# A change to a kernel

A Trainium2 kernel in Tile. Each change is traced through the code before it is run; then its result is given, and at the end why.

## The inputs

The reference program's inputs, by name, type and shape:

~~~text
x: float32 [64, 32, 256]
ctx_1024: float32 [64, 257, 256]
mask_Bx1xSxS2_bf0: bool [64, 1, 32, 257]
L0_xattn_q_w: float32 [256, 256]
L0_xattn_q_b: float32 [256]
L0_xattn_k_w: float32 [256, 256]
L0_xattn_k_b: float32 [256]
L0_xattn_v_w: float32 [256, 256]
L0_xattn_v_b: float32 [256]
L0_xattn_o_w: float32 [256, 256]
L0_xattn_o_b: float32 [256]
L0_attn_Wq: float32 [256, 256]
L0_attn_bq: float32 [256]
L0_attn_Wk: float32 [256, 256]
L0_attn_bk: float32 [256]
L0_attn_Wv: float32 [256, 256]
L0_attn_bv: float32 [256]
L0_attn_Wo: float32 [256, 256]
L0_attn_bo: float32 [256]
L0_ffn_weight: float8_e4m3fn [256, 256]
L0_ffn_weight_scale: float32 []
L0_ffn_bias: float32 [256]
L1_xattn_w_q: float32 [256, 256]
L1_xattn_b_q: float32 [256]
L1_xattn_w_k: float32 [256, 256]
L1_xattn_b_k: float32 [256]
L1_xattn_w_v: float32 [256, 256]
L1_xattn_b_v: float32 [256]
L1_xattn_w_o: float32 [256, 256]
L1_xattn_b_o: float32 [256]
L1_attn_gate_w1: float32 [256, 64]
L1_attn_gate_b1: float32 [64]
L1_attn_gate_w2: float32 [64, 32]
L1_attn_gate_b2: float32 [32]
L1_attn_U_w: float32 [256, 32]
L1_attn_V_w: float32 [256, 32]
L1_attn_conv_w: float32 [256, 3]
L1_attn_out_w: float32 [32, 256]
L1_attn_out_b: float32 [256]
L1_ffn_router_w: float32 [256, 8]
L1_ffn_router_b: float32 [8]
L1_ffn_sw1: float32 [256, 512]
L1_ffn_sb1: float32 [512]
L1_ffn_sw2: float32 [512, 256]
L1_ffn_sb2: float32 [256]
L1_ffn_rw1: float32 [8, 256, 512]
L1_ffn_rb1: float32 [8, 512]
L1_ffn_rw2: float32 [8, 512, 256]
L1_ffn_rb2: float32 [8, 256]
~~~

## The kernel

This version passes the check below. Parts that the changes do not touch are left out, as marked.

~~~python
from contextlib import ExitStack
import concourse.bass as bass
import concourse.tile as tile
from concourse import mybir
from concourse._compat import with_exitstack
F32 = mybir.dt.float32
BF16 = mybir.dt.bfloat16
I32 = mybir.dt.int32
U8 = mybir.dt.uint8
AF = mybir.ActivationFunctionType
ALU = mybir.AluOpType
AX = mybir.AxisListType
PSUM = bass.MemoryType.PSUM
P = 128
D = 256
NB, S, SK = 64, 32, 257
H, DH = 16, 16
NG, NT = 4, 4
GT = NT * P
NE, HID = 8, 512
# ... lines 21 to 32 left out
R_XO0, R_AO0, R_FF, R_XO1, R_GO, R_SB2, R_RB = 0, 256, 512, 768, 1024, 1280, 1536
N_ROW = 1544
N_GW1, N_U, N_V, N_RW = 0, 64, 96, 128
N_NARROW = 136
MF = (2 * NB * S) // (2 * P)
MT = MF + NE - 1
MH = 2 * MF + NE - 1
# ... lines 40 to 48 left out
def perceiver_kernel(ctx: ExitStack, tc: tile.TileContext, a: dict, out: bass.AP):
    nc = tc.nc
    const = ctx.enter_context(tc.tile_pool(name="const", bufs=1))
    wpool = ctx.enter_context(tc.tile_pool(name="weights", bufs=2))
    small = ctx.enter_context(tc.tile_pool(name="small", bufs=3))
    ypool = ctx.enter_context(tc.tile_pool(name="y", bufs=2))
    xs = [const.tile([P, NT, D], F32, tag=f"x{g}", name=f"x{g}") for g in range(NG)]
    x_view = a["x"].rearrange("(g t p) d -> g p t d", g=NG, p=P)
# ... lines 57 to 59 left out
    rows = const.tile([P, N_ROW], F32, tag="rows", name="rows")
# ... lines 61 to 64 left out
    def row(at, n=D):
        return rows[:, at : at + n]
# ... lines 67 to 71 left out
    class InOrder:
        def __init__(self, engine):
            self.engine = engine
        def __getattr__(self, name):
            def issue(*args, **kw):
                ins = getattr(self.engine, name)(*args, **kw)
# ... lines 78 to 87 left out
    def norm_steps(g, eng=None, apart=False, ts=range(NT), by_act=False):
# ... lines 89 to 100 left out
        half = small.tile([P, n], I32, tag="half", name="half")
        vector.tensor_scalar(half, ve.bitcast(I32), 1, None, ALU.logical_shift_right)
        r0 = small.tile([P, n], I32, tag="r0", name="r0")
        vector.tensor_scalar(r0, half, -1.0, float(0x5F3759DF), ALU.mult, ALU.add)
        r = r0.bitcast(F32)
        for _ in range(3):
            sq = small.tile([P, n], F32, tag="sq", name="sq", bufs=6)
            rn = small.tile([P, n], F32, tag="rn", name="rn", bufs=6)
            if eng is vector:
# ... lines 110 to 145 left out
    def finish(pieces):
        while True:
            try:
                next(pieces)
            except StopIteration as end:
                return end.value
# ... lines 152 to 160 left out
        def get(shape, name, dt=F32):
            tag = tags[count[0] % len(tags)]
            count[0] += 1
            pool = later_psum[0] if tag in ("b3", "b4") else psum
            return pool.tile(shape, dt, tag=tag, name=name, bufs=1)
        return get
    def transposed(y, bank, yT):
        for pair in range(y.shape[1] // 2):
            ps = bank([P, 2, 2 * P], "psT")
            for c in range(2):
                for i in range(2):
                    turn(
                        ps[:, c, i * P : (i + 1) * P],
                        y[:, 2 * pair + i, c * P : (c + 1) * P],
                        ident,
                    )
            scalar.copy(yT[:, :, pair * 2 * P : (pair + 1) * 2 * P], ps)
        return yT
    def proj(ps, w, rhs):
        for k in range(2):
            mm(ps, lhsT=w(k), rhs=rhs(k), start=(k == 0), stop=(k == 1))
    attention = ExitStack()
    sb = attention.enter_context(tc.tile_pool(name="at", bufs=1))
    psum = attention.enter_context(tc.tile_pool(name="at_p", bufs=1, space=PSUM))
    pair_pool = ExitStack()
    pair_psum = pair_pool.enter_context(tc.tile_pool(name="at_pair", bufs=1, space=PSUM))
    later_psum = []
    vb_places = ("vb0", "vb1", "vb2", "vb3")
    wide = ("f0", "f1", "f2", "f3", "f4", "f5")
    def small_attentions(layers, first_loads, decode, sides, load_layer1, layer1):
        cos, sin = (cst[:, at : at + S] for at in (C_COS, C_SIN))
        cosq, sinq = (cst[:, at : at + S] for at in (C_COSQ, C_SINQ))
        m4r = cst[:, C_M4R : C_M4R + 4]
        NBT = GT // S
        v_rows = nc.dram_tensor("v_rows", (2, NG, GT, D), F32, kind="Internal").ap()
        pa = ring(psum, "b0", "b1", "b2")
        po = ring(psum, "b6", "b7")
        yTs, kvTs = ring(sb, *wide[0:2]), ring(sb, *wide[2:4])
        near_, part_, far_ = (
            ring(sb, "n0", "n1"), ring(sb, "p0", "p1"), ring(sb, "r0", "r1", "r2"),
        )
        sc_, e_, eT_ = ring(sb, "sc0", "sc1"), ring(sb, "e0", "e1", "e2"), ring(sb, "eT0", "eT1")
        qT_, o_, cT_ = ring(sb, "q0", "q1"), ring(sb, "o0", "o1"), ring(sb, "c0", "c1")
        vbs = []
        for i in range(2):
            vbs.append([])
            for half in range(2):
                vb = sb.tile([P, NBT // 2, 4, 4, DH], F32, tag=vb_places[2 * i + half], name="vb")
                vbs[i].append(vb)
        masks = []
        def mask(which):
            at = C_CAUSAL[which]
# ... lines 213 to 226 stand in the diff
            gpsimd.tensor_tensor(xs[g][:, t], xs[g][:, t], row(layer["o_row"]), ALU.add)
        def group(n, kvT):
            layer, g = order[n]
            return dict(layer, n=n, g=g, kvT=kvT)
        def opened(it):
            yT = transposed(it["y"], pa, yTs([P, 2, GT], "yT"))
            it["yT"] = yT
            if not it["from_ctx"]:
                it["kvT"] = yT
        def rotated(it, i, c):
            src, cs, sn = (
                (it["kvT"], cos, sin) if i == 1 else (it["yT"], cosq, sinq)
            )
            place = "kT" if i == 1 else "qT"
            if c == 0:
                it[place] = kT_all if i == 1 else qT_([P, 2, GT], "qT")
            dst = it[place]
            w, v0 = it["w"], it["v0"]
            ps = pa([P, GT], "ps_qk")
            proj(ps, lambda k: w[:, i, k, c * P : (c + 1) * P], lambda k: src[:, k, :])
            def by_place(table):
                return table.rearrange("p (o q) -> p o q", o=1).to_broadcast([P, 16, S])
            def by_seq(tile_):
                return tile_.rearrange("p (b q) -> p b q", q=S)
            bias = vec[:, v0 + 2 * i + c : v0 + 2 * i + c + 1]
            part = part_([P, GT], "part")
            vector.scalar_tensor_tensor(
                by_seq(part), by_seq(ps), bias, by_place(sn), ALU.add, ALU.mult
# ... lines 255 to 261 stand in the diff
                gpsimd.tensor_tensor(by_seq(near), by_seq(near), by_place(cs), ALU.mult)
            else:
                vector.scalar_tensor_tensor(
                    by_seq(near), by_seq(ps), bias, by_place(cs), ALU.add, ALU.mult
                )
            return lambda: gpsimd.tensor_tensor(dst[:, c, :], near, far, ALU.add)
        def spread_keys(it, half, c, part):
            if (c, part) == (0, 0):
                it["kb"][half] = sb.tile(
                    [P, 2, NBT // 2, 4, S], F32, tag=f"kb{half}", name="kb"
                )
            kb, kT = it["kb"][half], it["kT"]
            src = kT[:, c, half * D : (half + 1) * D].rearrange("p (b k) -> p b k", k=S)
            for h in range(2 * part, 2 * part + 2):
                mine = m4r[:, h : h + 1]
                if h != 1:
                    scalar.activation(kb[:, c, :, h, :], src, AF.Copy, scale=mine)
                else:
                    gpsimd.tensor_scalar(
                        kb[:, c, :, h, :], src, mine, 1.0, ALU.mult, ALU.mult
                    )
        def values(it, pair):
            if pair == 0:
                it["v"] = sb.tile([P, NT, D], F32, tag=wide[5], name="v")
            v, kvT, w = it["v"], it["kvT"], it["w"]
            ps_v = pa([P, 2, D], "ps_v")
            for i in range(2):
                t = 2 * pair + i
                proj(
                    ps_v[:, i, :],
                    lambda k: kvT[:, k, t * P : (t + 1) * P],
                    lambda k: w[:, 2, k, :],
                )
            scalar.copy(v[:, 2 * pair : 2 * pair + 2, :], ps_v)
            rows_g = v_rows[it["i"], it["g"]]
            sync.dma_start(
                out=rows_g[pair * D : (pair + 1) * D].rearrange("(t p) d -> p t d", p=P),
                in_=v[:, 2 * pair : 2 * pair + 2, :],
            )
        def blocks(it, half):
            vb = vbs[it["n"] % 2]
            it["vb"] = vb
            rows_h = v_rows[it["i"], it["g"]][half * D : (half + 1) * D].rearrange(
                "(b k) d -> k b d", k=S
            )
            for h in range(4):
                sync.dma_start(
                    out=vb[half][S * h : S * (h + 1), :, h].rearrange("k b g e -> k b (g e)"),
                    in_=rows_h[:, :, 64 * h : 64 * (h + 1)],
                )
        def scores(now, t):
            qT, kb = now["qT"], now["kb"][t // 2]
            pair_bank = pair_psum.tile([P, 2, 512], F32, tag="b34", name="pair_bank")
            for half in range(2):
                rows_h = slice(64 * half, 64 * half + 64)
                for b in range(4):
                    mm(
                        pair_bank[b * S : (b + 1) * S, half, 0:D],
# ... lines 320 to 325 left out
            for c in range(2):
                for b in range(4):
                    for half in range(2):
                        rows_h, at = slice(64 * half, 64 * half + 64), t * P + b * S
                        mm(
                            pair_bank[b * S : (b + 1) * S, half, c * P : (c + 1) * P],
# ... lines 332 to 361 left out
                    tile_s["e"][:, 4 * hg : 4 * hg + 4, :].rearrange("p h k -> p (h k)"),
                    ident,
                )
            eT = eT_([P, 4, P], "eT")
            scalar.copy(eT, ps_t)
            tile_s["eT"] = eT
        def context(tile_s):
            t, eT = tile_s["t"], tile_s["eT"]
            vb = tile_s["now"]["vb"][t // 2]
            ps_o = po([P, 4, 4, DH], "ps_o")
            for hg in range(4):
                for b in range(4):
                    mm(
                        ps_o[b * S : (b + 1) * S, hg],
                        lhsT=eT[:, hg, b * S : (b + 1) * S],
                        rhs=vb[:, 4 * (t % 2) + b, :, hg, :],
                        start=True,
                        stop=True,
                        skip_group_check=True,
                    )
            o = o_([P, H, DH], "o")
            vector.tensor_tensor(
                o,
                ps_o.rearrange("p g h e -> p (g h) e"),
                tile_s["sm"][:, :, None].to_broadcast([P, H, DH]),
                ALU.mult,
            )
            tile_s["o"] = o.rearrange("p h e -> p (h e)")
        def by_feature(tile_s):
            v0 = tile_s["now"]["v0"]
            ps_c = po([P, 2, P], "ps_c")
            for c in range(2):
                turn(ps_c[:, c, :], tile_s["o"][:, c * P : (c + 1) * P], ident)
            cT = cT_([P, 2, P], "cT")
            for c in range(2):
                scalar.activation(
                    cT[:, c, :], ps_c[:, c, :], AF.Identity, bias=vec[:, v0 + 4 + c : v0 + 5 + c]
                )
            tile_s["cT"] = cT
        def project(tile_s):
            now, cT = tile_s["now"], tile_s["cT"]
            ps_p = po([P, D], "ps_p")
            proj(ps_p, lambda k: cT[:, k, :], lambda k: now["w"][:, 3, k, :])
            x = xs[now["g"]][:, tile_s["t"], :]
            vector.tensor_tensor(x, ps_p, x, ALU.add)
        order = [(layer, g) for layer in layers for g in range(NG)]
        last = len(order) - 1
        in_order[0] = all_in_order[0] = True
        shared_bank[0] = pa
        kT_all = sb.tile([P, 2, GT], F32, tag=wide[4], name="kT")
        eye = sb.tile([P, S], BF16, tag="eye", name="eye")
        loads = first_loads()
# ... lines 414 to 423 stand in the diff
        it["kb"] = [None, None]
        adds = [rotated(it, 1, 0)]
        opened(it)
        mask(1)
        vector.tensor_tensor(eye, ident[:, 0:S], ident[:, 64 : 64 + S], ALU.add)
# ... lines 429 to 444 stand in the diff
        after["y"] = finish(steps)
        for half in range(2):
            blocks(it, half)
        now = it
        line = [None] * 5
# ... lines 450 to 468 stand in the diff
                kb_now = None
                if n <= last:
                    if t < 2:
                        kb_now = (now, 1, t)
                    elif after is not None:
                        kb_now = (after, 0, t - 2)
                due, adds = adds, []
                if t == 0:
# ... lines 477 to 519 stand in the diff
                    later_psum.append(
                        attention.enter_context(tc.tile_pool(name="at_late", bufs=1, space=PSUM))
                    )
                if line[2]:
                    context(line[2])
                if line[1]:
# ... lines 526 to 532 stand in the diff
                line = [None] + line[:-1]
            now = after
# ... lines 535 to 540 stand in the diff
        sync.dma_start(out=cst, in_=a["consts"])
        sync.dma_start(out=vec, in_=a["vecs"])
# ... lines 543 to 560 stand in the diff
        scratch = sb.tile([P, 4, D], F32, tag="yT", name="scratch")
        u, neg, e_f, scale = (scratch[:, i, :] for i in range(4))
        bits = scale.bitcast(I32)
        for c in range(2):
            vector.tensor_copy(u, raw[:, c * D : (c + 1) * D])
            vector.tensor_scalar(neg, u, 128.0, None, ALU.is_ge)
            yield
            vector.scalar_tensor_tensor(u, neg, -128.0, u, ALU.mult, ALU.add)
            vector.tensor_copy(bits, u)
            yield
            vector.tensor_scalar(bits, bits, 3, None, ALU.logical_shift_right)
            vector.tensor_copy(e_f, bits)
            yield
            vector.scalar_tensor_tensor(u, e_f, -8.0, u, ALU.mult, ALU.add)
            vector.tensor_scalar(bits, e_f, 1.0, 120.0, ALU.max, ALU.add)
            yield
            vector.tensor_scalar(bits, bits, 23, None, ALU.logical_shift_left)
            vector.tensor_scalar(e_f, e_f, 1.0, None, ALU.min)
            yield
            vector.scalar_tensor_tensor(u, u, 0.125, e_f, ALU.mult, ALU.add)
# ... lines 581 to 587 stand in the diff
        y = yield from norm_steps(g)
        for t in range(NT // 2):
            gpsimd.tensor_tensor(x[:, t], x[:, t], row(R_FF), ALU.add)
        yield
        am = small.tile([P, NT], F32, tag="am", name="am")
        vector.tensor_reduce(am, y, AX.X, ALU.max, apply_absolute_value=True)
        xsc = small.tile([P, NT], F32, tag="xsc", name="xsc")
        vector.tensor_scalar(xsc, am, 1e-12, 1.0 / 448.0, ALU.max, ALU.mult)
        rsc = small.tile([P, NT], F32, tag="rsc", name="rsc")
        vector.reciprocal(rsc, xsc)
        osc = small.tile([P, NT], F32, tag="osc", name="osc")
        vector.tensor_scalar(osc, xsc, vec[:, V_WS : V_WS + 1], None, ALU.mult)
        for t in range(NT // 2, NT):
            gpsimd.tensor_tensor(x[:, t], x[:, t], row(R_FF), ALU.add)
        yield
        for t in range(NT):
            gpsimd.tensor_scalar(
                y[:, t], y[:, t], rsc[:, t : t + 1], 1.0, ALU.mult, ALU.mult
            )
        yield
        qs, qTs = [], []
        def rounded(pair):
            v = y[:, 2 * pair : 2 * pair + 2, :]
            big = sb.tile([P, 2, D], F32, tag="big", name="big")
            vector.tensor_scalar(
                big.bitcast(I32), v.bitcast(I32), 0x7F800000, None, ALU.bitwise_and
            )
            vector.tensor_scalar(big, big, 2.0**-6, 1.5 * 2.0**20, ALU.max, ALU.mult)
            vector.tensor_tensor(v, v, big, ALU.add)
            q = sb.tile([P, 2, D], BF16, tag=f"fq{pair}", name="q")
            vector.tensor_tensor(q, v, big, ALU.subtract)
            qs.append(q)
        def by_feature(pair):
            ps = shared_bank[0]([P, 2, 2 * P], "ps_qT", BF16)
            for c in range(2):
                for i in range(2):
                    turn(ps[:, c, i * P : (i + 1) * P], qs[pair][:, i, c * P : (c + 1) * P], ident_bf)
# ... lines 625 to 631 stand in the diff
                    ps[:, i, :],
                    lambda k: qTs[pair][:, k, i * P : (i + 1) * P],
                    lambda k: w8[:, k, :],
                )
            for i in range(2):
                t = 2 * pair + i
                x = xs[g][:, t, :]
                vector.scalar_tensor_tensor(
                    x, ps[:, i, :], osc[:, t : t + 1], x, ALU.mult, ALU.add
                )
        rounded(0)
        yield
        rounded(1)
        yield
        by_feature(0)
        by_feature(1)
        yield
        outputs(0)
        yield
        outputs(1)
    mixer_yT, hubs = ring(sb, "yT", "q0"), ring(sb, "r0", "r1")
    convs = ring(sb, "big", "cv")
    half_b = const.tile([P, 1], F32, tag="halfb", name="half_b")
    def mixer(g, ts, eng=None, by_act=True):
        n, t0, N = len(ts), ts[0], len(ts) * P
        x = xs[g]
        steps = norm_steps(g, eng, True, ts, by_act)
        next(steps)
        yield
        next(steps)
        yield
        if n > 2:
            next(steps)
            yield
        y = finish(steps)
        for t in ts:
            gpsimd.tensor_tensor(x[:, t], x[:, t], row(R_GO), ALU.add)
        yield
        yT = transposed(y, shared_bank[0], mixer_yT([P, 2, N], "yT"))
        yield
        ps = shared_bank[0]([P, N], "ps_huv")
        proj(ps, lambda k: narrow[:, k, 0:P], lambda k: yT[:, k, :])
        hub = hubs([P, N], "hub")
        scalar.activation(hub[0:64], ps[0:64], AF.Relu, bias=vec[0:64, V_GB1 : V_GB1 + 1])
        sums = sb.tile([P, N], F32, tag="r2", name="sums")
        for i in range(n):
            at = slice(i * P, (i + 1) * P)
            vector.tensor_tensor_scan(
                sums[32:64, at], keep[96:P], ps[96:P, at], 0.0, ALU.mult, ALU.add
            )
        vector.scalar_tensor_tensor(hub[64:96], sums[32:64], 0.5, ps[64:96], ALU.mult, ALU.mult)
        yield
# ... lines 684 to 690 left out
        for c in range(2):
# ... lines 692 to 705 left out
            conv.append(got)
            if n > 2 or c == 1:
                yield
        for pair in range(n // 2):
            ps = shared_bank[0]([P, 2, D], "ps_x")
            for i in range(2):
                at = slice((2 * pair + i) * P, (2 * pair + i + 1) * P)
                for c in range(2):
                    turn(ps[:, i, c * P : (c + 1) * P], conv[c][:, at], ident)
            mine = x[:, t0 + 2 * pair : t0 + 2 * pair + 2, :]
            vector.tensor_tensor(mine, ps, mine, ALU.add)
    nt_all = NG * NT
    y_rows = nc.dram_tensor("y_rows", (NB * S, D), F32, kind="Internal").ap()
# ... lines 719 to 732 left out
    def feature_rows(g):
        i = g // 2
        if ("yT", i) not in yTs:
            yTs["yT", i] = sb.tile([P, 2, 2, GT], F32, tag=vb_places[i], name=f"yT{i}")
        return yTs["yT", i][:, g % 2]
    def normed(g, ts, eng=None, by_act=True):
        n, t0 = len(ts), ts[0]
        x = xs[g]
        steps = norm_steps(g, eng, True, ts, by_act)
        next(steps)
        yield
        next(steps)
        yield
        if n > 2:
            next(steps)
            yield
        y = finish(steps)
        sync.dma_start(
            out=y_rows.rearrange("(g t p) d -> g p t d", g=NG, p=P)[g][:, t0 : t0 + n], in_=y
        )
        for t in ts:
            gpsimd.tensor_tensor(x[:, t], x[:, t], row(R_SB2), ALU.add)
# ... lines 755 to 764 left out
        at = g * NT + t0
# ... lines 766 to 771 left out
    def choose(t0, n):
        def part(name, tag, shape, dt=F32):
            return routed(name, tag, [P, nt_all, *shape], dt)[:, t0 : t0 + n]
        lg, pe = part("lg", "fq1", [NE]), part("pe", "fqT0", [NE])
# ... lines 776 to 786 left out
        left = part("left", "f4", [NE])
        best = [part(f"best{i}", ("f5", "o1")[i], [NE]) for i in range(2)]
# ... lines 789 to 803 left out
        vector.tensor_tensor(part("chosen", "c0", [NE], BF16), *best, ALU.add)
    hid_bank, out_bank = either("b3", "b4"), ring(psum, "b2", "b6")
    hidden_rows = {}
    def shared_hidden(g, c):
        if g not in hidden_rows:
            if g < 2:
                hidden_rows[g] = sb.tile([P, 4, GT], F32, tag=vb_places[2 + g], name="hT")
            else:
                both = sb.tile([P, 2, 4, GT], F32, tag="kb1", name="hT")
                hidden_rows[2], hidden_rows[3] = both[:, 0], both[:, 1]
        ps = hid_bank([P, GT], "ps_sh")
# ... lines 815 to 817 left out
    def shared_outputs(g, t):
# ... lines 819 to 829 left out
        if t % 2 == 1:
            x = xs[g][:, t - 1 : t + 1, :]
            owed.append(lambda: vector.tensor_tensor(x, ps, x, ALU.add))
# ... lines 833 to 837 left out
    hidden_units = iter([(g, c) for g in range(NG) for c in range(4)])
    output_units = iter([(g, t) for g in range(NG) for t in range(NT)])
# ... lines 840 to 845 left out
    def late_pieces():
# ... lines 847 to 849 left out
        last_pieces.append(normed(2, range(4)))
# ... lines 851 to 868 left out
    def cross_attention(loaded):
        nt = NG * NT
# ... lines 871 to 902 left out
        kl = sb.tile([P, 2, NB], F32, tag="kl", name="kl")
        vl = sb.tile([P, 2, NB], F32, tag="vl", name="vl")
        def last_rows(i, dst):
            ps = pkv([P, 2, NB], "ps_l")
# ... lines 907 to 912 left out
            if i == 1:
                bias = vec[:, V_X1K : V_X1K + 2][:, :, None].to_broadcast([P, 2, NB])
# ... lines 915 to 917 left out
        def queries(yT, c, qT):
            ps = pkv([P, GT], "ps_q")
# ... lines 920 to 923 left out
        def by_feature(y):
            return transposed(y, pkv, sb.tile([P, 2, GT], F32, tag="yT", name="yT"))
# ... lines 926 to 970 left out
        def scores(tile_s, b):
# ... lines 972 to 1005 left out
            tile_s["e"].append(e)
            def weights():
                vector.reciprocal(sm, sm)
                gpsimd.tensor_tensor(
                    tile_s["last"][:, b, :], e[:, :, S1], sm, ALU.mult
# ... lines 1011 to 1016 left out
        def spread(tile_s):
            tile_s["spread"] = []
            for j in range(2):
                x = lx_[j]([P, 8, S], "lx")
                gpsimd.tensor_tensor(
                    x,
                    tile_s["last"].rearrange("p b (c j) -> p (b c) j", j=2)[:, :, j : j + 1].to_broadcast([P, 8, S]),
# ... lines 1024 to 1026 left out
                tile_s["spread"].append(x)
# ... lines 1028 to 1050 left out
        def values(tile_s, b):
            ct = tile_s["ct"]
            ps_v = pkv([P, 2, D], "ps_v")
            for kc in range(2):
                proj(
                    ps_v[:, kc, :],
                    lambda k: ct[:, k, b, kc * P : (kc + 1) * P],
                    lambda k: w[:, 2, k, :],
                )
            v = v_([P, 2, D], "v")
            scalar.copy(v, ps_v)
            return v
        def turned(tile_s, b, half, eT):
            e = tile_s["e"][b]
            ps_t = psum.tile([P, 2, 2, P], F32, tag="b5", name="ps_t")
            for i in range(2):
                for kc in range(2):
                    turn(
                        ps_t[:, i, kc, :],
                        e[:, 2 * half + i, kc * P : (kc + 1) * P],
                        ident,
                    )
            eT.append(eT_[half]([P, 2, 2, P], "eT"))
            vector.tensor_copy(eT[half], ps_t)
        def context(tile_s, b, eT, v):
# ... lines 1076 to 1080 left out
            for c in range(2):
                for kc in range(2):
                    for pair in range(4):
                        at, of = 32 * pair, 64 * (pair % 2)
                        mm(
                            ps_o[at : at + 32, c, :, b % 2, :],
                            lhsT=v[:, kc, c * P + at : c * P + at + 32],
                            rhs=eT[c][:, pair // 2, kc, of : of + 64],
# ... lines 1089 to 1118 left out
        fetched.append(fetch_context(1))
# ... lines 1120 to 1127 left out
        qT = qT_([P, 2, GT], "qT")
# ... lines 1129 to 1133 left out
        def side_work(g):
# ... lines 1135 to 1137 left out
            def bias(t):
                gpsimd.tensor_tensor(xs[g][:, t], xs[g][:, t], row(R_XO1), ALU.add)
# ... lines 1140 to 1146 left out
            qT_next[0] = qT_([P, 2, GT], "qT")
# ... lines 1148 to 1152 left out
        done, before = None, None
        weights, own_heads = None, None
        for i in range(nt + 2):
            g, t = divmod(i, NT)
            after = None
            if i < nt:
                if t == 0:
                    side = side_work(g + 1) if g + 1 < NG else last_sides
                now.update(g=g, t=t, e=[], qb=qb_next)
                now["last"] = last_([P, 4, 4], "last")
                if i + 2 < nt:
                    fetched.append(fetch_context(i + 2))
                elif i + 2 == nt:
                    load_shared()
                if i + 1 < nt:
                    after = fetched.pop(0)
# ... lines 1169 to 1175 left out
            for b in range(4 if i <= nt else 0):
                if before is not None:
# ... lines 1178 to 1184 left out
                if done is not None and b == 1:
                    project(done)
                if before is not None:
                    v = values(before, b)
# ... lines 1189 to 1191 left out
                next(side, None)
                if after is not None:
                    if b == 0:
                        last_column(after)
                    if b == 2:
                        mask_rows(after)
                    if t < NT - 1 and b >= 2:
                        qb_next.append(head_blocks(qT_next[0], t + 1, b - 2))
                    if t == NT - 1 and b == 3:
                        qb_next = [head_blocks(qT_next[0], 0, c) for c in range(2)]
                    keys(after, b)
                if now is not None:
                    weights = scores(now, b)
                if before is not None:
# ... lines 1206 to 1210 left out
            done, before, now = before, now, after
# ... lines 1212 to 1215 left out
    lasts = sb.tile([P, 2, NB], F32, tag="lasts", name="lasts")
    def load_layer1():
        w_layer1.append(wpool.tile([P, 4, 2, D], F32, tag="w", name="w_w_l1x"))
# ... lines 1219 to 1228 left out
    def first_sides():
        steps = linear(0)
        yield next(steps)
        yield
        yield next(steps)
        yield next(steps)
        yield next(steps)
        yield next(steps)
        yield
        yield next(steps)
        yield
        yield next(steps)
        yield
        yield next(steps)
        yield next(steps)
        finish(steps)
        yield
        steps = norm_steps(0, apart=True)
        yield next(steps)
        yield next(steps)
        yield
        first_y.append(finish(steps))
        for t in range(NT):
            gpsimd.tensor_tensor(xs[0][:, t], xs[0][:, t], row(R_XO1), ALU.add)
    first_y = []
    layer1 = cross_attention(w_layer1)
    small_attentions(
        [
            {"i": 0, "w": w_cur, "v0": V_L0[0], "from_ctx": True, "o_row": R_XO0},
            {"i": 1, "w": w_next, "v0": V_L0[1], "from_ctx": False, "o_row": R_AO0},
# ... lines 1259 to 1267 left out
    def mixture():
        nt = nt_all
        n2 = 2 * nt
        r_rows = nc.dram_tensor("r_rows", (2 * NB * S + MH * P, D), F32, kind="Internal").ap()
# ... lines 1272 to 1274 left out
        def carved(tag, shape, name, dt=F32, size=256):
# ... lines 1276 to 1282 left out
            part = whole[:, at : at + n]
            if dt is not F32:
                part = part.bitcast(dt)
            if len(shape) == 2:
                part = part.rearrange("p (a b) -> p a b", b=shape[1])
            return part
# ... lines 1289 to 1352 left out
        pos, pw = carved("w8", [n2], "pos"), carved("w8", [n2], "pw")
# ... lines 1354 to 1359 left out
        t_i = carved("w8", [2, NE], "t_i", I32)
# ... lines 1361 to 1363 left out
        fills = carved("w8", [2, NE], "fills")
# ... lines 1365 to 1367 left out
        low = carved("kl", [2 * NE, NE], "low", size=2 * NB)
# ... lines 1369 to 1374 left out
        first = carved("w8", [2, NE], "first")
        vector.tensor_reduce(first.rearrange("p w e -> p (w e)"), low, AX.X, ALU.add)
        past = carved("w8", [NE], "past")
        vector.tensor_tensor(past, first[:, 0], pairs, ALU.add)
        all_pairs = past[:, NE - 1 : NE]
        wider = carved("w8", [1], "wider")
        vector.tensor_scalar(wider, all_pairs, float(MF), None, ALU.max)
        in_turn = carved("w8", [NE], "in_turn")
        vector.tensor_scalar(in_turn, first[:, 1], all_pairs, None, ALU.add)
        alone = carved("w8", [NE], "alone")
        vector.scalar_tensor_tensor(alone, in_turn, wider, in_turn, ALU.min, ALU.add)
        apart = carved("w8", [NE], "apart")
        vector.scalar_tensor_tensor(apart, past, -2.0, alone, ALU.mult, ALU.add)
        full = carved("w8", [NE], "full")
# ... lines 1389 to 1405 left out
        part = carved("lv0", [2, n2], "part")
        vector.tensor_copy(part, part_i)
# ... lines 1408 to 1469 left out
        vector.tensor_tensor(
            in_tile,
            part[:, 0, :, None].to_broadcast([P, n2, MH]),
# ... lines 1473 to 1475 left out
        adds = wide_a[:, n2 * MH :].rearrange("p (k a m) -> p k a m", a=2, m=MH)
        for i in range(2):
            at = T_ROW + 32 * i
            vector.tensor_tensor(
                adds[:, :, i],
# ... lines 1481 to 1487 left out
        for i in range(0, n2, per):
            at = ats([P, per, P], "at", BF16)
            vector.tensor_tensor(
                at,
                part[:, 1, i : i + per, None].to_broadcast([P, per, P]),
# ... lines 1493 to 1495 left out
            for k in range(per):
                mm(
                    ps_i.rearrange("p a m -> p (a m)"),
                    lhsT=at[:, k, :],
                    rhs=adds[:, i + k].rearrange("p a m -> p (a m)"),
# ... lines 1501 to 1514 left out
        vector.tensor_scalar(read_i, read_i, NB * S - 1, None, ALU.bitwise_and)
# ... lines 1516 to 1551 left out
        def outputs(it):
# ... lines 1553 to 1565 left out
            for i in range(n):
# ... lines 1567 to 1576 left out
                written.append(wrote.ins)
# ... lines 1578 to 1616 left out
        r_view = r_rows[: 2 * NB * S].rearrange("(w g t p) d -> g p w t d", w=2, g=NG, p=P)
# ... lines 1618 to 1621 left out
        for g in range(NG):
# ... lines 1623 to 1639 left out
        for g in range(1, NG):
            sum_up(g)
    out_view = out.rearrange("(g t p) d -> g p t d", g=NG, p=P)
    mixture()
    attention.close()
def _constants():
# ... lines 1646 to 1651 left out
    c[:, C_M2 : C_M2 + 2] = p[:, None] % 32 // DH == np.arange(2)
    c[:, C_R : C_R + S] = p[:, None] % S == np.arange(S)
    e = np.arange(NE)
    c[:, C_LT : C_LT + NE * NE] = (e[None, :] < e[:, None]).reshape(-1)
    c[:, C_RANK : C_RANK + NE] = NE - e
    later = np.arange(S)[None, :] > (p % S)[:, None]
    c[:, C_CAUSAL[0] : C_CAUSAL[0] + S] = np.where(later, MASKED, 0.0)
    c[:, C_CAUSAL[1] : C_CAUSAL[1] + S] = np.where(later, -1e9, 0.0)
    freq = (1.0 / 10000.0 ** (np.arange(8) / 8)).astype(np.float32)
    angle = (np.arange(S, dtype=np.float32)[None, :] * freq[:, None]).astype(np.float64)
    cos = np.cos(angle)[p % 8]
    sin = np.sin(angle)[p % 8] * np.where(p % 64 < 32, 1.0, -1.0)[:, None]
    c[:, C_COS : C_COS + S], c[:, C_SIN : C_SIN + S] = cos, sin
    c[:, C_COSQ : C_COSQ + S], c[:, C_SINQ : C_SINQ + S] = cos * DH**-0.5, sin * DH**-0.5
    c[:, C_B4 : C_B4 + 4] = p[:, None] // S == np.arange(4)
    c[:, C_M4R : C_M4R + 4] = p[:, None] % 32 // 8 == np.arange(4)
    return c
def _routing():
    import numpy as np
    p = np.arange(P)
    c = np.zeros((P, N_ROUTE), np.float32)
    c[:, T_BEFORE : T_BEFORE + P] = p[:, None] < p[None, :]
    c[:, T_BEFORE + P : T_BEFORE + 2 * P] = 1.0
    c[:, T_J : T_J + MH] = np.arange(MH)
    c[:, T_Q : T_Q + P] = p
    row = 1 + np.arange(32) * P + p[:, None]
    c[:, T_ROW : T_ROW + 32], c[:, T_ROW + 32 : T_ROW + 64] = row // 64, row % 64
    c[:, T_COL : T_COL + MT] = [2 * j if j < MF else MF + j for j in range(MT)]
    c[:, T_SPARE : T_SPARE + MH] = 2 * NB * S + 1 + np.arange(MH) * P + p[:, None]
    return c
def _layouts(i):
    import numpy as np
    def square(w):
        return np.asarray(w).reshape(-1, P, w.shape[-1]).transpose(1, 0, 2)
    def cols(v):
        return np.asarray(v).reshape(-1, P).T
    def low(v, at=0):
        got = np.zeros((P, 1), np.float32)
        got[at : at + v.shape[0], 0] = v
        return got
    def among(w, rows, r0, cols, c0):
        got = np.zeros((rows, cols), np.float32)
        got[r0 : r0 + w.shape[0], c0 : c0 + w.shape[1]] = w
        return got
    j = np.arange(D)
    head, half, pair = j % P // 64 * 8 + j // P * 4 + j % 32 // 8, j % 64 // 32, j % 8
    by_half, by_pair = head * DH + half * 8 + pair, head * DH + 2 * pair + half
    by_swap = j ^ (j // P * 32)
    by_head = (j % 64 // DH * 4 + j // 64) * DH + j % DH
    q, k, v, o = (i[f"L0_xattn_{n}_w"].T for n in "qkvo")
    q2, k2, v2, o2 = (i[f"L0_attn_W{n}"] for n in "qkvo")
    ct = i["ctx_1024"].reshape(16, 4, SK, 2, P).transpose(0, 4, 3, 1, 2)
# ... lines 1704 to 1710 stand in the diff
        "w_l0x": np.stack([square(m) for m in (q[:, by_half], k[:, by_half], v[:, by_head], o)], 1),
        "w_l0a": np.stack([square(m) for m in (q2[:, by_pair], k2[:, by_pair], v2[:, by_head], o2)], 1),
        "w_l1x": np.stack(
            [
                square(i[f"L1_xattn_w_{n}"].T[:, by_swap if n in "qk" else j]) for n in "qkvo"
            ],
            1,
        ),
        "w_fp8": np.ascontiguousarray(square(i["L0_ffn_weight"].T)).view(np.uint8).reshape(P, 2 * D),
        "narrow": square(
            np.concatenate(
                [i["L1_attn_gate_w1"], i["L1_attn_U_w"], i["L1_attn_V_w"], i["L1_ffn_router_w"]], 1
            )
        ),
        "gate_w2": among(np.asarray(i["L1_attn_gate_w2"]), 64, 0, P, 64),
        "out_w": among(np.asarray(i["L1_attn_out_w"]), 96, 64, D, 0),
        "eb2": np.repeat(np.concatenate([i["L1_ffn_sb2"][None], i["L1_ffn_rb2"]])[:, None], P, 1),
        "route": _routing(),
        "ew1": np.stack(
            [
                np.concatenate([square(m).reshape(P, -1), cols(b)], 1)
                for m, b in zip(
                    (i["L1_ffn_sw1"], *i["L1_ffn_rw1"]), (i["L1_ffn_sb1"], *i["L1_ffn_rb1"])
                )
            ]
        ),
        "ew2": np.stack([square(m) for m in (i["L1_ffn_sw2"], *i["L1_ffn_rw2"])]),
    }
    vecs = []
    for layer, names, order in (
        ("L0_xattn", ("q_b", "k_b", "v_b"), by_half),
        ("L0_attn", ("bq", "bk", "bv"), by_pair),
    ):
        bq, bk, bv = (i[f"{layer}_{n}"] for n in names)
        vecs += [cols(b) for b in (bq[order], bk[order], bv)]
    vecs += [cols(i[f"L1_xattn_b_{n}"][by_swap if n in "qk" else j]) for n in "qkv"]
    vecs += [low(i["L1_attn_gate_b1"]), low(i["L1_attn_gate_b2"], 64)]
    vecs += [i["L1_attn_conv_w"].reshape(2, P, 3).transpose(1, 0, 2).reshape(P, 6)]
    vecs += [np.broadcast_to(i["L0_ffn_weight_scale"], (P, 1))]
    got["vecs"] = np.concatenate(vecs, 1)
    got["rows"] = np.concatenate(
        [
            i[n]
            for n in (
                "L0_xattn_o_b", "L0_attn_bo", "L0_ffn_bias", "L1_xattn_b_o",
                "L1_attn_out_b", "L1_ffn_sb2", "L1_ffn_router_b",
            )
        ]
    )
    return {n: np.ascontiguousarray(m) for n, m in got.items()}
def kernel(**inputs):
    import numpy as np
# ... lines 1763 to 1770 left out
    out = nc.dram_tensor("out", (NB * S, D), F32, kind="ExternalOutput").ap()
# ... lines 1772 to 1774 left out
    return r.results[0]["out"].reshape(NB, S, D)
~~~

## The check

Each version is built for the chip and then run in the instruction-level simulator with its race detector on. The run must end, and the outputs must be finite and agree with the reference within bounds. A version can fail by a data race, a semaphore race, a deadlock, NaN or inf, wrong values, a read of memory that it has not written, or a refusal by the build. The simulator fills memory that was never written with NaN and refuses most reads of bytes that still belong to an earlier tile. Tile gives a tile its slot at its first write; tiles of one tag take their slots in the order in which the code first writes them, while other ready work may be reordered; a deadlock over slots is found when the kernel is built. The race detector takes semaphore waits and drains, with what follows from them, as order. Queue order serves between TensorE's matmuls and transposes, except in the row-tile case below; on another engine it does not order a compute instruction's write after an earlier compute instruction's read, whatever the distance. It also counts as data races, when nothing orders them, two engines on one PSUM bank and 32-partition quadrant, reads included; two matmuls from different row tiles of one tiling mode into one bank and quadrant; and two Pool instructions in which different Q7 cores both read or both write the same 16 partitions, the cores being counted from each operand's start partition. A wait on an engine's compute instruction covers its earlier compute instructions. Most reads of SBUF or PSUM bytes last written under another tensor's name are refused, padding included.

## Change 1, to the kernel above

~~~diff
--- before.py
+++ after.py
@@ -213,14 +213,14 @@
             mk = sb.tile([P, 8, S], BF16, tag=f"lx{which}", name=f"mk{which}")
             scalar.copy(mk, cst[:, at : at + S][:, None, :].to_broadcast([P, 8, S]))
             masks.append(mk)
-        def clear(vb):
-            gpsimd.memset(vb.rearrange("p b h g e -> p (b h g e)"), 0.0)
+        def clear(vb, engine):
+            engine.memset(vb.rearrange("p b h g e -> p (b h g e)"), 0.0)
         def fetch(n):
             layer, g = order[n]
             if not layer["from_ctx"]:
                 return None
             kvT = kvTs([P, 2, GT], "kvT")
-            sync.dma_start(out=kvT, in_=a["ctx32T"][:, :, g * GT : (g + 1) * GT])
+            sync.dma_start(out=kvT, in_=a["ctx32T"][g])
             return kvT
         def add_bias(n, t):
             layer, g = order[n]
@@ -255,7 +255,8 @@
             )
             far = far_([P, GT], "far")
             for at in range(0, P, S):
-                sync.dma_start(out=far[at : at + S, :], in_=part[at ^ S : (at ^ S) + S, :])
+                queue = scalar if (it["n"], i, c) == (0, 0, 1) and at >= 2 * S else sync
+                queue.dma_start(out=far[at : at + S, :], in_=part[at ^ S : (at ^ S) + S, :])
             near = near_([P, GT], "near")
             if it["n"] > 0:
                 scalar.activation(near, ps, AF.Identity, bias=bias)
@@ -414,10 +415,11 @@
         next(loads)
         it = group(0, fetch(0))
         next(loads)
+        after = group(1, fetch(1))
+        next(loads)
         for half in range(2):
-            clear(vbs[0][half])
-        for half in range(2):
-            clear(vbs[1][half])
+            clear(vbs[0][half], vector)
+            clear(vbs[1][half], gpsimd)
         scalar.copy(ident_bf, ident)
         mask(0)
         it["y"] = finish(norm_steps(order[0][1], vector))
@@ -429,16 +431,15 @@
         steps = norm_steps(order[1][1], vector, apart=True)
         next(steps)
         adds.append(rotated(it, 1, 1))
-        next(steps)
-        after = group(1, fetch(1))
-        for add in adds:
-            add()
-        adds = [rotated(it, 0, 0)]
+        adds[0]()
+        for part in range(2):
+            spread_keys(it, 0, 0, part)
+        adds.append(rotated(it, 0, 0))
         adds.append(rotated(it, 0, 1))
-        for c in range(2):
-            for part in range(2):
-                spread_keys(it, 0, c, part)
-        for add in adds:
+        adds[1]()
+        for part in range(2):
+            spread_keys(it, 0, 1, part)
+        for add in adds[2:]:
             add()
         for pair in range(2):
             values(it, pair)
@@ -450,19 +451,21 @@
         adds = []
         layer1_loads = load_layer1()
         for n in range(len(order) + 1):
-            if n >= last:
-                after = None
-            elif n > 0:
-                after = group(n + 1, kvT)
-                after["y"] = y
+            if n > 0:
+                after = coming
             if after is not None:
                 after["kb"] = [None, None]
-            kvT = None
+            kvT = coming = None
             if n + 2 <= last:
                 side = norm_steps(order[n + 2][1], None if n else vector, apart=True)
             else:
                 side = sides
-            y = None
+            def prepare(at):
+                if n + 2 <= last and at:
+                    try:
+                        next(side)
+                    except StopIteration as end:
+                        return end.value
             for t in range(NT):
                 if line[2]:
                     turned(line[2])
@@ -477,43 +480,42 @@
                     for add in due:
                         add()
                     due = []
-                    if after is not None:
-                        opened(after)
                 if kb_now:
                     spread_keys(*kb_now, 0)
                 if line[4]:
                     project(line[4])
                 if after is None:
                     next(layer1, None)
-                elif t > 0:
-                    adds.append(rotated(after, *((1, 1), (0, 0), (0, 1))[t - 1]))
+                else:
+                    y = prepare(t % 2 == 1)
+                    adds.append(rotated(after, *((1, 0), (1, 1), (0, 0), (0, 1))[t]))
                 if line[3]:
                     by_feature(line[3])
-                if n + 2 <= last:
-                    try:
-                        next(side)
-                    except StopIteration as end:
-                        y = end.value
-                else:
+                prepare(t % 2 == 0)
+                if n + 2 > last:
                     next(side, None)
                     next(side, None)
                 if n > 0:
                     add_bias(n - 1, t)
-                if n > 0 and t != 1:
-                    next(decode, None)
+                if n > 0 and t % 2 == 0:
+                    next(decode, None); print("dec",n,t)
                 for add in due:
                     add()
                 if kb_now:
                     spread_keys(*kb_now, 1)
                 if after is None:
                     next(layer1, None)
-                elif t == 0:
-                    adds.append(rotated(after, 1, 0))
-                elif t < 3:
-                    values(after, t - 1)
-                else:
+                elif t % 2 == 0:
+                    values(after, t // 2)
+                    if (n, t) == (0, 0):
+                        opened(after)
+                elif t == 3:
                     for half in range(2):
                         blocks(after, half)
+                    if n + 2 <= last:
+                        coming = group(n + 2, kvT)
+                        coming["y"] = y
+                        opened(coming)
                 line[0] = scores(now, t) if n <= last else None
                 if (n, t) == (last, NT - 1):
                     pair_pool.close()
@@ -526,7 +528,7 @@
                     sums(line[1])
                 if t == 0 and n + 2 <= last:
                     kvT = fetch(n + 2)
-                elif n < 2:
+                elif n < 3:
                     next(loads, None)
                 elif n >= last - 2:
                     next(layer1_loads, None)
@@ -535,6 +537,10 @@
         shared_bank[0] = ring(psum, "b0", "b1")
     w_next = wpool.tile([P, 4, 2, D], F32, tag="w", name="w_w_l0a")
     def first_loads():
+        def row_load(at, n=D):
+            sync.dma_start(
+                out=rows[:, at : at + n], in_=a["rows"][at : at + n].partition_broadcast(P)
+            )
         sync.dma_start(out=xs[0], in_=x_view[0])
         sync.dma_start(out=w_cur[:, 1], in_=a["w_l0x"][:, 1])
         yield
@@ -543,18 +549,22 @@
         for i in (0, 2):
             sync.dma_start(out=w_cur[:, i], in_=a["w_l0x"][:, i])
         sync.dma_start(out=xs[1], in_=x_view[1])
+        yield
         sync.dma_start(out=xs[2], in_=x_view[2])
-        yield
         sync.dma_start(out=w_cur[:, 3], in_=a["w_l0x"][:, 3])
+        row_load(R_XO0)
         sync.dma_start(out=xs[3], in_=x_view[3])
         yield
-        sync.dma_start(out=rows, in_=a["rows"].partition_broadcast(P))
-        yield
         sync.dma_start(out=raw, in_=a["w_fp8"])
+        for at in (R_AO0, R_FF, R_XO1, R_GO):
+            yield
+            row_load(at)
         for i in range(0, 4, 2):
             yield
             for k in range(i, i + 2):
                 sync.dma_start(out=w_next[:, k], in_=a["w_l0a"][:, k])
+        yield
+        row_load(R_SB2, D + NE)
     w8 = sb.tile([P, 2, D], BF16, tag="w8", name="w8")
     raw = sb.tile([P, 2 * D], U8, tag="raw", name="raw")
     def decode_fp8():
@@ -581,7 +591,7 @@
             vector.tensor_tensor(u, u, scale, ALU.mult)
             yield
             vector.tensor_scalar(neg, neg, -2.0, 1.0, ALU.mult, ALU.add)
-            vector.tensor_tensor(w8[:, c, :], u, neg, ALU.mult)
+            vector.tensor_tensor(w8[:, c, :], u, neg, ALU.mult); print("W8", c)
             yield
     def linear(g):
         x = xs[g]
@@ -625,7 +635,9 @@
             qT = sb.tile([P, 2, 2 * P], BF16, tag=f"fqT{pair}", name="qT8")
             scalar.copy(qT, ps)
             qTs.append(qT)
+        print("lin")
         def outputs(pair):
+            print("OUT",pair)
             ps = shared_bank[0]([P, 2, D], "ps_ff")
             for i in range(2):
                 proj(
@@ -1704,7 +1716,9 @@
     got = {
         "consts": _constants(),
         "x": i["x"].reshape(NB * S, D),
-        "ctx32T": square(i["ctx_1024"][:, :S].reshape(NB * S, D).T),
+        "ctx32T": square(i["ctx_1024"][:, :S].reshape(NB * S, D).T)
+        .reshape(P, 2, NG, GT)
+        .transpose(2, 0, 1, 3),
         "ctxT": ct[..., :-1].reshape(16, P, -1),
         "ctx_last": ct[..., -1].transpose(1, 2, 0, 3).reshape(P, 2, NB),
         "mask": i["mask_Bx1xSxS2_bf0"].reshape(16, P, SK),
~~~

### Trace

1. The hunks, in order.
 - `clear(vb, engine)`: the `vb0..vb3` memsets are split over vector and gpsimd. `fetch` reads `a["ctx32T"][g]`.
 - `rotated`: two `far` DMAs of item 0, (i,c)=(0,1), go to the scalar queue.
 - Startup: `fetch(1)` and a third `next(loads)` move earlier; the adds and `spread_keys` interleave (tags n0/n1, r0..r2, f4, kb0).
 - Loop head: `coming`, `prepare`.
 - Loop body: rotations run at every t, values at t=0 and t=2, `opened` at t=3; decode is stepped at t=0 and t=2 only, with a print.
 - Loads: the condition becomes `n < 3`; `first_loads` splits `rows` into pieces.
 - `decode_fp8` and `linear` gain prints (w8 is [P,2,D] BF16).
 - `_layouts`: `ctx32T` becomes (NG,P,2,GT).

2. Layout. `square` gives (128,2,2048); the reshape to (128,2,4,512) and transpose(2,0,1,3) give (4,128,2,512). `a["ctx32T"][g]` is [128,2,512], the shape of `kvT`, with the same columns as the old slice. It closes.

3. Startup near ring. (1,0) takes n0 and (1,1) takes n1. `adds[0]()` frees n0 for (0,0). Does (0,1) deadlock on n1? It needs the add of (1,1), `adds[1]()`, which is written after it. That add is on gpsimd. For n=0 `near` is written by vector, and `rotated` issues nothing on gpsimd for n=0. Ahead of the add on gpsimd stand only `adds[0]` and the h==1 spread, and neither needs (0,1). The vector write can therefore wait for the add without a cycle. `far` has three slots, and its fourth use needs r0, freed by `adds[0]()`.

4. kT_all (f4). At t=0, `rotated(after,1,0)` only queues its add, which runs at t=1 and writes c=0. `spread_keys(now,1,t)` read c=0 at t=0 and reads c=1 at t=1. The add for c=1 runs at t=2, after that read. At t=2 and t=3 the spreads of `after` read c=0 (written at t=1) and c=1 (written at t=2, by `for add in due`). The order matches the data.

5. `prepare`. Real steps are t=0 second call, t=1 first, t=2 second, t=3 first: four per n, and the fourth returns into `y` at t=3. The removed code also took four, its fourth also supplying `y`, so the generator has three yields. `coming["y"] = y` therefore gets the tile for n ≤ 5. With n=6 the side is `sides` and `after` is the item made at n=5; at n=7 `coming` was None. `opened(after)` at (0,0) comes before the first use of its `yT`, the (0,0) rotation at t=2; `kvT` of item 1 was fetched at startup.

6. Loads. Three steps run at startup: the third covers xs[2], w_cur[:,3], R_XO0 and xs[3]. In the loop, n=0 t=1,2,3 give raw, R_AO0, R_FF; n=1 gives R_XO1, R_GO, w_next 0-1; n=2 gives w_next 2-3, then R_SB2 with 264 columns (1280 to 1544 = N_ROW). Who reads first? `add_bias(0,·)` at n=1 wants R_XO0, loaded at startup. w_next is first read by rotations of item 4 at n=3. Raw is read by decode at n=1. All are written earlier.

7. Decode count. Each c in `decode_fp8` has seven yields: is_ge, bits copy, e_f copy, 120 add, min, scale multiply, w8 write. No yield stands before the loop. So `w8[:, 0]` is written on step 7 and `w8[:, 1]` on step 14. The removed line `if n > 0 and t != 1` gave three steps per n: step 14 was n=5, t=2. The new `if n > 0 and t % 2 == 0` gives two per n: n=1 has steps 1-2, n=4 has 7-8, n=6 has 11-12, n=7 has 13 at t=0 and 14 at t=2. No other `next(decode` appears in the printed loop or startup.

8. Who reads w8, and when? `outputs` in `linear` uses `rhs` `w8[:, k, :]` for k=0 and 1. `linear(0)` is driven by `first_sides`. Steps of `sides` begin at n=6 (8 > 7), two per t. n=6 takes steps 1-8; n=7 takes 9-10 at t=0, 11-12 at t=1, 13-14 at t=2. In `first_sides` the yields in order are: 1 next, 2 blank, 3-6 next, 7 blank, 8 next, 9 blank, 10 next, 11 blank, 12 and 13 next; then `finish(steps)` runs in step 14.

9. Which step holds `outputs`? After its norm, `linear` has seven yields, with `outputs(0)` between the sixth and seventh and `outputs(1)` after the last. The nine `next(steps)` must not exhaust it, so the norm has at least two yields. With two, `outputs(0)` is in step 13; with more, it is in step 14. `outputs(1)` is in step 14 in every case. So both lie at n=7, t=2, whatever the left-out lines of `norm_steps` hold.

10. Order inside n=7, t=2. The code reads `if n + 2 > last:` with two `next(side, None)`, then `add_bias`, then `next(decode, None)`. The side steps come first. `outputs` therefore issues matmuls on `w8[:, 1, :]` before the instruction that writes it has been traced. Could a dependency save it? Tile follows RAW from earlier accesses; the later write becomes a WAR after the matmul, so it is made to wait. The w8 slot exists since step 7 (n=4, t=0), with only its c=0 half written. The k=1 matmul thus reads 256 bf16 columns per partition that nothing has written under that name.

11. Remaining places. vector.memset on SBUF F32 tiles is legal. A DMA issued from the scalar queue is ordinary HWDGE according to the Trainium skill's page on DMA, and Tile adds its semaphores. The prints touch nothing on the chip.

12. Weighing. The fault of steps 7 to 10 is fixed by program order, so it holds on every schedule: a matmul reads the second half of w8 before its only writer. The memory is unwritten and holds NaN, so a NaN report is the near alternative, but the cause and first event is the unwritten read. The forecast is a failure by reading memory never written.

Verdict before the run: it reads memory that it has not written, or goes out of bounds (chance of passing: 3 in 100).

### Result

The version read memory that it had not written, or went out of bounds.

~~~text
RuntimeError: Attempt to read data for sbuf tensor w8_86 (id: 16) accessed memory that's uninitialized
~~~

## Trying a fix

Steps 7 to 10 found it: w8_86 is `w8`, whose half `w8[:, 1]` is still unwritten when `outputs` reads it. The decode condition set it off. A repair must supply all 14 decode steps earlier; three per n restores a margin that mere reordering at n=7 would lack.

~~~diff
--- before.py
+++ after.py
@@ -498,5 +498,5 @@
                 if n > 0:
                     add_bias(n - 1, t)
-                if n > 0 and t % 2 == 0:
+                if n > 0 and t != 1:
                     next(decode, None); print("dec",n,t)
                 for add in due:
~~~

Step 7 now falls at n=3, t=0 and step 14 at n=5, t=2, before `sides` starts at n=6, so both halves of `w8` precede every matmul on them. `raw` is loaded at n=0, t=1, before decode step 1. The remaining risk is a race or slot fault that the early stop hid, in the new rotations, the split loads or the Pool work. Chance of passing: 82 in 100.

The patched version passed the check.

The run confirms that three decode steps per n remove the refusal, with every race and value check passed; the patched version was not run on a chip. The patch cures the fault: both halves of `w8` get their data before `outputs` is traced. It gives up only the change's two-per-n cadence. The loads, rotations and Pool work passed only together, so no hunk is proven alone.

## Why change 1 failed

Tile builds its read-after-write waits from accesses already traced, so a write traced after a read can only be made to wait for it. The code fixes the order of the two hand-stepped generators, and the refusal fits that order.

In the kernel before the change, the gate `t != 1` wrote the last half of `w8` at n=5, t=2, two trips of t before `sides` is first stepped at n=6, t=0.

A chip would multiply by whatever bytes the slot held (not run), so its FFN results would be wrong.

The trace in hindsight. The forecast was right. Steps 7 to 10 decided it, and their recount holds.

Step 3 is false in "stand only `adds[0]` and the h==1 spread": the memsets `clear(vbs[1][half], gpsimd)` also precede on gpsimd. They do not depend on (0,1), so its conclusion survives.

Step 1 is false in "a third `next(loads)` move earlier": the startup had two, and the third is added.

Steps 7 and 8 rest on a left-out part of a call for `decode` being `decode_fp8` and `sides` being `first_sides`. The failing result and the pass of the patched version both fit that. The failing result also settles step 12's choice between an unwritten read and a NaN report.

To carry over. When a change alters how often a hand-stepped generator is advanced, recount at which trip its last write falls and compare it with the first read by the other stepped generator, including their order within that same trip.
